# A change to a kernel

A Trainium2 kernel in Tile for eight cores. Each change is traced through the code before it is run; then its result is given, and at the end why.

## The inputs

From the reference program:

~~~python
kernel_name = 'mk_adj_resnorm_d2_adj_256_182b1b'
~~~

The reference program's inputs, by name, type and shape, before any split over the cores:

~~~text
x: bfloat16 [3327, 256]
adj: bfloat16 [3327, 3327]
L0_gnn_gat_W: bfloat16 [3, 256, 256]
L0_gnn_gat_a: bfloat16 [3, 512, 1]
L0_gnn_edge_Wih: bfloat16 [768, 256]
L0_gnn_edge_Whh: bfloat16 [768, 256]
L0_gnn_edge_bih: bfloat16 [768]
L0_gnn_edge_bhh: bfloat16 [768]
L0_gnn_node_Wih: bfloat16 [768, 256]
L0_gnn_node_Whh: bfloat16 [768, 256]
L0_gnn_node_bih: bfloat16 [768]
L0_gnn_node_bhh: bfloat16 [768]
L1_gnn_W: bfloat16 [4, 256, 64]
L1_gnn_a: bfloat16 [4, 128, 1]
~~~

## The kernel

This version passes the check below. Lines that stand in the diff are not repeated here, as marked.

~~~python
from contextlib import ExitStack
import numpy as np
import ml_dtypes
import concourse.bass as bass
import concourse.tile as tile
from concourse import mybir
from concourse.masks import make_identity
BF = mybir.dt.bfloat16
F32 = mybir.dt.float32
# ... lines 10 to 16 stand in the diff
B0 = -5.0
MAGIC = 12582912.0
def input_shard_spec():
    return {}
def bc(ap, shape):
    return ap.to_broadcast(shape)
def kernel(tc, ins, outs):
    nc = tc.nc
    V, S, G, T, SY = nc.vector, nc.scalar, nc.gpsimd, nc.tensor, nc.sync
    out = outs[0]
    adj, x_in = ins["adj"], ins["x"]
    pid = nc.partition_id()
    row0 = pid * NI
    tri = np.zeros((96, 480), np.float32)
    for h in range(3):
        for k2 in range(NB):
            for k in range(NB):
                w = max(k2 - k, 0)
                for g in range(4):
                    tri[h * NB + k2, h * 128 + g * NB + k] = w
                tri[h * NB + k2, 384 + h * NB + k] = w
    sel = np.zeros((96, 4), np.float32)
    sel2 = np.zeros((3, 384), np.float32)
    for h in range(3):
        sel[h * NB:(h + 1) * NB, h] = 1.0
        sel2[h, h * 128:(h + 1) * 128] = 1.0
    iot = np.broadcast_to(np.arange(NB, dtype=np.float32) + B0, (128, NB))
    c_tri = nc.inline_tensor(tri.astype(ml_dtypes.bfloat16), name="c_tri")
    c_sel = nc.inline_tensor(sel, name="c_sel")
    c_sel2 = nc.inline_tensor(sel2, name="c_sel2")
    c_iot = nc.inline_tensor(np.ascontiguousarray(iot).astype(ml_dtypes.bfloat16), name="c_iot")
    with ExitStack() as es_:
        sb = es_.enter_context(tc.sbuf_pool(name="sb", bufs=1))
        x1_ = ExitStack()
        p1 = x1_.enter_context(tc.sbuf_pool(name="p1", bufs=1))
        ident = sb.tile([128, 128], BF, name="ident")
        make_identity(nc, ident[:])
# ... lines 54 to 116 stand in the diff
        junk = p1.tile([128, D], F32, name="junk")
        for b in range(2):
            for w_ in range(2):
                for h in range(3):
                    V.tensor_tensor_reduce(out=junk[:], in0=W0[:, b, h, :], in1=a0[:, h, w_ * 256:(w_ + 1) * 256],
                                           scale=1.0, scalar=0.0, op0=ALU.mult, op1=ALU.add,
                                           accum_out=wa[:, b, w_ * 3 + h:w_ * 3 + h + 1])
        was = p1.tile([128, 2, 18], BF, name="was")
        wr = p1.tile([128, 2, 6], F32, name="wr")
        V.tensor_copy(was[:, :, 0:6], wa[:])
        V.tensor_tensor(out=wr[:], in0=wa[:], in1=was[:, :, 0:6], op=ALU.subtract)
        V.tensor_copy(was[:, :, 6:12], wr[:])
        V.tensor_tensor(out=wr[:], in0=wr[:], in1=was[:, :, 6:12], op=ALU.subtract)
        V.tensor_copy(was[:, :, 12:18], wr[:])
        xT = sb.tile([128, 2, NI], BF, name="xT")
        AT = sb.tile([128, NJ, NI], BF, name="AT")
        P = sb.tile([128, NJ, NI], BF, name="P")
        Z = sb.tile([128, NJ, NI], BF, name="Z")
        dbc = sb.tile([128, NI], BF, name="dbc")
        pzm = p1.tile([128, 4, 40], BF, name="pzm")
        PZ = p1.tile([128, NJ, 40], BF, name="PZ")
        E = sb.tile([128, NJ, 6], F32, name="E")
        em = sb.tile([128, 4, 6], F32, name="em")
        negc = sb.tile([128, 4], F32, name="negc")
        nsT = sb.tile([128, 2, NI], BF, name="nsT")
# ... lines 142 to 157 stand in the diff
            V.tensor_copy(us[:], up[:])
            V.tensor_tensor(out=u[:], in0=us[:, :, 0:6], in1=us[:, :, 6:12], op=ALU.add)
            V.tensor_tensor(out=u[:], in0=u[:], in1=us[:, :, 12:18], op=ALU.add)
            V.tensor_tensor(out=vv[:, :, 0, 0:3], in0=u[:, :, 0:3], in1=u[:, :, 3:6], op=ALU.subtract)
            V.tensor_tensor(out=vv[:, :, 0, 3:6], in0=u[:, :, 3:6], in1=u[:, :, 0:3], op=ALU.subtract)
            V.tensor_copy(vv[:, :, 1, 0:3], u[:, :, 3:6])
            V.tensor_copy(vv[:, :, 1, 3:6], u[:, :, 0:3])
            pz4 = pzm[:].rearrange("p t (w c) -> p t w c", w=2)
            V.memset(pzm[:], 0.0)
            V.memset(pz4[:, :, 0, 18:19], -1.0)
            V.memset(pz4[:, :, 1, 18:19], 1.0)
            for s_ in range(3):
                V.tensor_copy(pz4[:, :, :, 6 * s_:6 * s_ + 6], vv[:])
                if s_ < 2:
                    V.tensor_tensor(out=vv[:], in0=vv[:], in1=pz4[:, :, :, 6 * s_:6 * s_ + 6], op=ALU.subtract)
# ... lines 173 to 212 stand in the diff
            V.scalar_tensor_tensor(out=em[:], in0=em[:], scalar=0.2, in1=em[:], op0=ALU.mult, op1=ALU.max)
            gather(E, em, 6)
            nsp = [ps.tile([128, NI], F32, name=f"nsp{b}", tag=f"nsp{b}") for b in range(2)]
            for jt in range(NJ):
                for b in range(2):
                    T.matmul(nsp[b][:], lhsT=x[:, jt, b * 128:(b + 1) * 128], rhs=AT[:, jt, :], start=(jt == 0), stop=(jt == NJ - 1))
            for b in range(2):
                S.copy(nsT[:, b, :], nsp[b][:])
            for m in range(4):
                for b in range(2):
                    wp = ps.tile([128, 768], BF, name="wp", tag="tp", bufs=2)
                    for c in range(6):
                        T.transpose(wp[:, c * 128:(c + 1) * 128], WG[m][:, c, b * 128:(b + 1) * 128], ident[:])
                    S.copy(wT[m][:, b, :], wp[:])
            bp = ps.tile([128, 24], BF, name="bp", tag="mm", bufs=2)
            T.transpose(bp[:], braw[:], ident[0:24, 0:24])
            V.tensor_copy(bT[:], bp[:])
        x1_.close()
        x2_ = ExitStack()
        p2 = x2_.enter_context(tc.sbuf_pool(name="p2", bufs=1, reuse_waits="tile"))
        brz = sb.tile([128, 2, 4], F32, name="brz")
        for m in range(2):
            V.tensor_tensor(out=brz[:, m, :], in0=bT[:, 12 * m:12 * m + 4], in1=bT[:, 12 * m + 6:12 * m + 10], op=ALU.add)
        V.tensor_scalar(out=brz[:], in0=brz[:], scalar1=0.5, scalar2=None, op0=ALU.mult)
        wraw = p2.tile([128, 2, 264], BF, name="wraw")
        wext = sb.tile([128, 2, 265], BF, name="wext")
        wl = p2.tile([128, 2, 8], F32, name="wl")
        junk = p2.tile([128, 64], F32, name="junk2")
        for b in range(2):
            V.tensor_copy(wraw[:, b, 0:256], W1[:, b, :, :].rearrange("p h o -> p (h o)"))
            for w_ in range(2):
                for h in range(4):
                    V.tensor_tensor_reduce(out=junk[:, 0:64], in0=W1[:, b, h, :], in1=a1[:, h, 64 * w_:64 * w_ + 64],
                                           scale=1.0, scalar=0.0, op0=ALU.mult, op1=ALU.add,
                                           accum_out=wl[:, b, 4 * w_ + h:4 * w_ + h + 1])
        V.tensor_copy(wraw[:, :, 256:264], wl[:])
        onm = sb.tile([128, 128], BF, name="onm")
        V.memset(onm[:], 1.0 / 256)
        V.memset(wext[:, :, 264:265], 1.0 / 256)
        OHV = p2.tile([128, 3, 28, NB], BF, name="OHV")
        eqk = p2.tile([128, 3, NJ, NB], BF, name="eqk")
        OHS = p2.tile([128, NJ, 3 * NB], BF, name="OHS")
        OHT = [p2.tile([128, 7, 128], BF, name=f"OHT{h}") for h in range(3)]
        Th = [p2.tile([128, NI], BF, name=f"Th{h}") for h in range(3)]
        rdb = [p2.tile([128, NI], F32, name=f"rdb{h}") for h in range(3)]
        numT = p2.tile([128, 3, 2, NI], BF, name="numT")
        supT = p2.tile([128, 2, NI], BF, name="supT")
        yE = p2.tile([128, 2, NI], F32, name="yE")
        yT = sb.tile([128, 2, NI], BF, name="yT")
        def gru(ps, src, m, pre):
            wi, wh = wT[2 * m], wT[2 * m + 1]
            trz = p2.tile([128, 4, NI], BF, name=pre + "trz")
            nn = p2.tile([128, 2, NI], BF, name=pre + "nn")
            u1 = p2.tile([128, 2, NI], F32, name=pre + "u1")
            def mm(dst, w, rhs, c, st, sp):
                for b in range(2):
                    T.matmul(dst, lhsT=w[:, b, c * 128:(c + 1) * 128], rhs=rhs[:, b, :], start=st and b == 0, stop=sp and b == 1)
            for c in range(4):
                pp = ps.tile([128, NI], F32, name="gp", tag="gp", bufs=2)
                mm(pp[:], wh, xT, c, True, False)
                mm(pp[:], wi, src, c, False, True)
                S.activation(out=trz[:, c, :], in_=pp[:], func=AF.Tanh, scale=0.5, bias=brz[:, m, c:c + 1])
            for c in range(2):
                pg = ps.tile([128, NI], F32, name="gp", tag="gp", bufs=2)
                mm(pg[:], wh, xT, 4 + c, True, True)
                V.tensor_scalar(out=u1[:, c, :], in0=pg[:], scalar1=bT[:, 12 * m + 10 + c:12 * m + 11 + c], scalar2=0.5, op0=ALU.add, op1=ALU.mult)
                V.scalar_tensor_tensor(out=u1[:, c, :], in0=trz[:, c, :], scalar=1.0, in1=u1[:, c, :], op0=ALU.add, op1=ALU.mult)
                pi = ps.tile([128, NI], F32, name="gp", tag="gp", bufs=2)
                mm(pi[:], wi, src, 4 + c, True, True)
                V.tensor_tensor(out=u1[:, c, :], in0=u1[:, c, :], in1=pi[:], op=ALU.add)
                S.activation(out=nn[:, c, :], in_=u1[:, c, :], func=AF.Tanh, bias=bT[:, 12 * m + 4 + c:12 * m + 5 + c])
            w_ = p2.tile([128, 2, NI], BF, name=pre + "w")
            V.tensor_tensor(out=w_[:], in0=xT[:], in1=nn[:], op=ALU.subtract)
            V.scalar_tensor_tensor(out=w_[:], in0=trz[:, 2:4, :], scalar=1.0, in1=w_[:], op0=ALU.add, op1=ALU.mult)
            V.scalar_tensor_tensor(out=w_[:], in0=w_[:], scalar=0.5, in1=nn[:], op0=ALU.mult, op1=ALU.add)
            return w_
        kf = p2.tile([128, 3, NJ], F32, name="kf")
        ff = p2.tile([128, 3, NJ], F32, name="ff")
        kb = p2.tile([128, 3, NJ], BF, name="kb")
        vb = p2.tile([128, 3, NJ], BF, name="vb")
        Ep = E[:, :, 0:3].rearrange("p t c -> p c t")
        with tc.psum_pool(name="ps2", bufs=1) as ps:
            V.tensor_scalar(out=kf[:], in0=Ep, scalar1=1.0 / BW, scalar2=MAGIC, op0=ALU.mult, op1=ALU.add)
            V.tensor_scalar(out=kf[:], in0=kf[:], scalar1=MAGIC, scalar2=B0, op0=ALU.subtract, op1=ALU.max)
            V.tensor_scalar(out=kf[:], in0=kf[:], scalar1=B0 + NB - 1, scalar2=None, op0=ALU.min)
            V.tensor_copy(kb[:], kf[:])
            V.scalar_tensor_tensor(out=ff[:], in0=kf[:], scalar=-BW, in1=Ep, op0=ALU.mult, op1=ALU.add)
            V.tensor_scalar(out=ff[:], in0=ff[:], scalar1=BW / 2 + 0.5, scalar2=-BW / 2 - 0.5, op0=ALU.min, op1=ALU.max)
            S.activation(out=vb[:], in_=ff[:], func=AF.Exp)
            V.memset(OHV[:, :, 26:28, :], 0.0)
            for j0, j1 in ((0, 8), (8, 16), (16, 26)):
                n_ = j1 - j0
                sh = [128, 3, n_, NB]
                q_ = eqk[:, :, j0:j1, :]
                V.tensor_tensor(out=q_, in0=iota[:].unsqueeze(1).unsqueeze(1).to_broadcast(sh), in1=kb[:, :, j0:j1].unsqueeze(3).to_broadcast(sh), op=ALU.is_equal)
                v_ = vb[:, :, j0:j1].unsqueeze(3).to_broadcast(sh)
                V.tensor_tensor(out=OHS[:, j0:j1, :].rearrange("p t (h k) -> p h t k", h=3), in0=q_, in1=v_, op=ALU.mult)
                G.tensor_tensor(out=OHV[:, :, j0:j1, :], in0=q_, in1=v_, op=ALU.mult)
            sp = ps.tile([96, NI], F32, name="sp", tag="m0")
            for jt in range(NJ):
                T.matmul(sp[:], lhsT=OHS[:, jt, :], rhs=P[:, jt, :], start=(jt == 0), stop=(jt == NJ - 1))
            for h in range(3):
                op_ = ps.tile([128, 7, 128], BF, name="op_", tag="ph", bufs=2)
                for g in range(7):
                    T.transpose(op_[:, g, :], OHV[:, h, 4 * g:4 * g + 4, :].rearrange("p t k -> p (t k)"), ident[:])
                S.copy(OHT[h][:], op_[:])
            ind = p2.tile([96, NI], BF, name="ind")
            V.tensor_scalar(out=ind[:], in0=sp[:], scalar1=0.0, scalar2=None, op0=ALU.is_gt)
            for h in range(3):
                cp = ps.tile([128, NI], F32, name="cp", tag="gp", bufs=2)
                T.matmul(cp[:], lhsT=tri_s[:, h * 128:(h + 1) * 128], rhs=ind[:], start=True, stop=True)
                S.activation(out=Th[h][:], in_=cp[:], func=AF.Exp, scale=-BW)
            cp = ps.tile([128, NI], F32, name="cp", tag="gp", bufs=2)
            T.matmul(cp[0:96, :], lhsT=tri_s[:, 384:480], rhs=ind[:], start=True, stop=True)
            t96 = p2.tile([96, NI], F32, name="t96")
            S.activation(out=t96[:], in_=cp[0:96, :], func=AF.Exp, scale=-BW)
            V.tensor_tensor(out=t96[:], in0=t96[:], in1=sp[:], op=ALU.mult)
            dn = ps.tile([128, NI], F32, name="dn", tag="gp", bufs=2)
            T.matmul(dn[0:3, :], lhsT=sel_s[:, 0:3], rhs=t96[:], start=True, stop=True)
            rden = p2.tile([3, NI], F32, name="rden")
            V.tensor_scalar(out=rden[:], in0=dn[0:3, :], scalar1=1e-30, scalar2=3.0, op0=ALU.max, op1=ALU.mult)
            V.reciprocal(rden[:], rden[:])
            for h in range(3):
                rp = ps.tile([128, NI], F32, name="rp", tag="gp", bufs=2)
                T.matmul(rp[:], lhsT=sel2_s[:, h * 128:(h + 1) * 128], rhs=rden[:], start=True, stop=True)
                S.copy(rdb[h][:], rp[:])
            for h in range(3):
                npz = [ps.tile([128, NI], F32, name=f"np{b}", tag=f"m{b}") for b in range(2)]
                for k in range(13):
                    ph = ps.tile([128, 2, 512], F32, name="ph", tag="ph", bufs=2)
                    for q in range(2):
                        jt = 2 * k + q
                        g = 32 * (jt % 4)
                        T.matmul(ph[:, q, 0:NI], lhsT=OHT[h][g:g + 32, jt // 4, :], rhs=Th[h][g:g + 32, :], start=True, stop=True)
                    phs = p2.tile([128, 2, NI], BF, name="phs", tag="phs", bufs=3)
                    S.copy(phs[:], ph[:, :, 0:NI])
                    B = p2.tile([128, 2, NI], BF, name="B", tag="B", bufs=3)
                    V.tensor_tensor(out=B[:], in0=phs[:], in1=AT[:, 2 * k:2 * k + 2, :], op=ALU.mult)
                    for q in range(2):
                        jt = 2 * k + q
                        for b in range(2):
                            T.matmul(npz[b][:], lhsT=x[:, jt, b * 128:(b + 1) * 128], rhs=B[:, q, :], start=(jt == 0), stop=(jt == NJ - 1))
                for b in range(2):
                    V.tensor_tensor(out=numT[:, h, b, :], in0=npz[b][:], in1=rdb[h][:], op=ALU.mult)
            we = gru(ps, nsT, 0, "e")
            V.tensor_tensor(out=yE[:], in0=we[:], in1=dbc[:].unsqueeze(1).to_broadcast([128, 2, NI]), op=ALU.mult)
            V.tensor_tensor(out=yE[:], in0=yE[:], in1=xT[:], op=ALU.add)
            cw = ps.tile([128, 264], F32, name="cw", tag="gp", bufs=2)
            for b in range(2):
                T.matmul(cw[:], lhsT=onm[:], rhs=wraw[:, b, :], start=(b == 0), stop=(b == 1))
            for b in range(2):
                V.tensor_tensor(out=wext[:, b, 0:264], in0=wraw[:, b, :], in1=cw[:], op=ALU.subtract)
            for ob in range(2):
                su = ps.tile([128, NI], F32, name="su", tag="gp", bufs=2)
                for h in range(3):
                    for b in range(2):
                        T.matmul(su[:], lhsT=W0[:, b, h, ob * 128:(ob + 1) * 128], rhs=numT[:, h, b, :], start=(h == 0 and b == 0), stop=(h == 2 and b == 1))
                S.copy(supT[:, ob, :], su[:])
            wn = gru(ps, supT, 1, "n")
            yf = p2.tile([128, 2, NI], F32, name="yf")
            V.tensor_tensor(out=yf[:], in0=wn[:], in1=dbc[:].unsqueeze(1).to_broadcast([128, 2, NI]), op=ALU.mult)
# ... lines 374 to 379 stand in the diff
        PL = p3.tile([128, NJ, 268], BF, name="PL")
        gbc = p3.tile([128, 4, NI], BF, name="gbc")
# ... lines 382 to 411 stand in the diff
            V.tensor_scalar(out=sc[:], in0=sv[:], scalar1=60.0, scalar2=-60.0, op0=ALU.min, op1=ALU.max)
            dd = p3.tile([128, 4, 4], F32, name="dd")
            S.activation(out=dd[:], in_=sc[:, :, 4:8], func=AF.Exp, scale=0.2)
            gr = p3.tile([128, 4, 4], BF, name="gr")
            S.activation(out=gr[:], in_=sc[:, :, 0:4], func=AF.Exp, scale=-0.8)
            rr = p3.tile([128, 4, 4], F32, name="rr")
# ... lines 418 to 427 stand in the diff
            gather(PL, pl, 268)
# ... lines 429 to 442 stand in the diff
            S.activation(out=rall[:], in_=rall[:], func=AF.Exp, scale=0.8)
            acc = [ps.tile([128, 260], F32, name=f"acc{t}", tag=f"a{t}") for t in range(4)]
            for jt in range(NJ):
                M_ = p3.tile([128, 4, NI], BF, name="M_", tag="M_", bufs=3)
                for h in range(4):
# ... lines 448 to 477 stand in the diff
            [SY, S][r % 2].dma_start(out=out[r * NI:r * NI + 384, :].rearrange("(t p) d -> p t d", p=128), in_=OUT[:, 3 * r:3 * r + 3, :])
        ot4 = out[0:7 * NI, :].rearrange("(r c) d -> r c d", c=NI)
        S.dma_start(out=ot4[:, 384:400, :], in_=OUT[0:112, 24, :])
        S.dma_start(out=out[7 * NI + 384:7 * NI + 400, :], in_=OUT[112:128, 24, :])
        SY.dma_start(out=ot4[:, 400:416, :], in_=OUT[0:112, 25, :])
        SY.dma_start(out=out[7 * NI + 400:N, :], in_=OUT[112:127, 25, :])
~~~

## The check

Each version is built for the chip and then run in the instruction-level simulator with its race detector on. The run must end, and the outputs must be finite and agree with the reference within bounds. A version can fail by a data race, a semaphore race, a deadlock, NaN or inf, wrong values, a read of memory that it has not written, or a refusal by the build. The simulator fills memory that was never written with NaN and refuses most reads of bytes that still belong to an earlier tile. Tile gives a tile its slot at its first write; tiles of one tag take their slots in the order in which the code first writes them, while other ready work may be reordered; a deadlock over slots is found when the kernel is built.

## Change 1, to the kernel above

~~~diff
--- before.py
+++ after.py
@@ -10,7 +10,7 @@
 ALU = mybir.AluOpType
 AF = mybir.ActivationFunctionType
 N, D, NI, NJ = 3327, 256, 416, 26
-IT = [(0, 128), (128, 128), (256, 128), (384, 32)]
+IT = [0, 128, 256, 288]
 GROUPS = [list(range(8))]
 NB = 32
 BW = 72.0
@@ -54,63 +54,65 @@
         invid = sb.tile([128, 128], BF, name="invid")
         ones = p1.tile([128, 128], BF, name="ones")
         V.memset(ones[:], 1.0)
+        warm = p1.tile([128, NI], BF, name="warm")
+        V.memset(warm[:], 0.5)
         xl = p1.tile([128, 4, D], BF, name="xl")
-        V.memset(xl[:, 3, :], 0.0)
-        SY.dma_start(out=xl[:, 0:3, :], in_=x_in[bass.ds(row0, 384), :].rearrange("(t p) d -> p t d", p=128))
-        S.dma_start(out=xl[0:31, 3, :], in_=x_in[bass.ds(row0 + 384, 31), :])
+        A = p1.tile([128, 4, 3328], BF, name="A")
+        G.memset(xl[:, 3, :], 0.0)
+        G.memset(A[:, 3, :], 0.0)
+        G.memset(A[:, 0:3, 3327:3328], 0.0)
         last = (row0 + 415) % N
-        S.dma_start(out=xl[31:32, 3, :], in_=x_in[bass.ds(last, 1), :])
         W0 = sb.tile([128, 2, 3, D], BF, name="W0")
         a0 = p1.tile([128, 3, 512], BF, name="a0")
+        SY.dma_start(out=a0[:], in_=ins["L0_gnn_gat_a"].rearrange("h k o -> (h k o)").unsqueeze(0).to_broadcast([128, 1536]).rearrange("p (h k) -> p h k", h=3))
         for h in range(3):
             SY.dma_start(out=W0[:, :, h, :], in_=ins["L0_gnn_gat_W"][h].rearrange("(b p) o -> p b o", p=128))
-        S.dma_start(out=a0[:], in_=ins["L0_gnn_gat_a"].rearrange("h k o -> (h k o)").unsqueeze(0).to_broadcast([128, 1536]).rearrange("p (h k) -> p h k", h=3))
-        A = p1.tile([128, 4, 3328], BF, name="A")
-        V.memset(A[:, :, 3327:3328], 0.0)
+        SY.dma_start(out=xl[:, 0:3, :], in_=x_in[bass.ds(row0, 384), :].rearrange("(t p) d -> p t d", p=128))
+        SY.dma_start(out=xl[0:31, 3, :], in_=x_in[bass.ds(row0 + 384, 31), :])
+        SY.dma_start(out=xl[31:32, 3, :], in_=x_in[bass.ds(last, 1), :])
         for t in range(3):
-            [SY, S, SY][t].dma_start(out=A[:, t, 0:N], in_=adj[bass.ds(row0 + t * 128, 128), :])
-        S.dma_start(out=A[0:31, 3, 0:N], in_=adj[bass.ds(row0 + 384, 31), :])
-        S.dma_start(out=A[31:32, 3, 0:N], in_=adj[bass.ds(last, 1), :])
+            SY.dma_start(out=A[:, t, 0:N], in_=adj[bass.ds(row0 + t * 128, 128), :])
+        SY.dma_start(out=A[0:31, 3, 0:N], in_=adj[bass.ds(row0 + 384, 31), :])
+        SY.dma_start(out=A[31:32, 3, 0:N], in_=adj[bass.ds(last, 1), :])
         x = sb.tile([128, NJ, D], BF, name="x")
-        V.memset(x[96:128, 25, :], 0.0)
+        G.memset(x[96:128, 25, :], 0.0)
         for r in range(8):
             SY.dma_start(out=x[:, 3 * r:3 * r + 3, :], in_=x_in[r * NI:r * NI + 384, :].rearrange("(t p) d -> p t d", p=128))
         xt4 = x_in[0:7 * NI, :].rearrange("(r c) d -> r c d", c=NI)
-        S.dma_start(out=x[0:112, 24, :], in_=xt4[:, 384:400, :])
-        S.dma_start(out=x[112:128, 24, :], in_=x_in[7 * NI + 384:7 * NI + 400, :])
-        S.dma_start(out=x[0:112, 25, :], in_=xt4[:, 400:416, :])
-        S.dma_start(out=x[112:127, 25, :], in_=x_in[7 * NI + 400:N, :])
+        SY.dma_start(out=x[0:112, 24, :], in_=xt4[:, 384:400, :])
+        SY.dma_start(out=x[112:128, 24, :], in_=x_in[7 * NI + 384:7 * NI + 400, :])
+        SY.dma_start(out=x[0:112, 25, :], in_=xt4[:, 400:416, :])
+        SY.dma_start(out=x[112:127, 25, :], in_=x_in[7 * NI + 400:N, :])
+        iota = sb.tile([128, NB], BF, name="iota")
+        SY.dma_start(out=iota[:], in_=c_iot[:])
         tri_s = sb.tile([96, 480], BF, name="tri_s")
-        S.dma_start(out=tri_s[:], in_=c_tri[:])
-        sel_s = sb.tile([96, 4], F32, name="sel_s")
-        S.dma_start(out=sel_s[:], in_=c_sel[:])
-        sel2_s = sb.tile([3, 384], F32, name="sel2_s")
-        S.dma_start(out=sel2_s[:], in_=c_sel2[:])
-        iota = sb.tile([128, NB], BF, name="iota")
-        S.dma_start(out=iota[:], in_=c_iot[:])
+        SY.dma_start(out=tri_s[:], in_=c_tri[:])
         gn = ["L0_gnn_edge_Wih", "L0_gnn_edge_Whh", "L0_gnn_node_Wih", "L0_gnn_node_Whh"]
         gb = ["L0_gnn_edge_bih", "L0_gnn_edge_bhh", "L0_gnn_node_bih", "L0_gnn_node_bhh"]
         WG = []
+        braw = p1.tile([24, 128], BF, name="braw")
         for m, n_ in enumerate(gn):
             w = p1.tile([128, 6, D], BF, name=f"wg{m}")
             SY.dma_start(out=w[:], in_=ins[n_].rearrange("(c p) d -> p c d", p=128))
+            SY.dma_start(out=braw[6 * m:6 * m + 6, :], in_=ins[gb[m]].rearrange("(c p) -> c p", p=128))
             WG.append(w)
-        braw = p1.tile([24, 128], BF, name="braw")
-        for m, n_ in enumerate(gb):
-            S.dma_start(out=braw[6 * m:6 * m + 6, :], in_=ins[n_].rearrange("(c p) -> c p", p=128))
+        sel_s = sb.tile([96, 4], F32, name="sel_s")
+        SY.dma_start(out=sel_s[:], in_=c_sel[:])
+        sel2_s = sb.tile([3, 384], F32, name="sel2_s")
+        SY.dma_start(out=sel2_s[:], in_=c_sel2[:])
         W1 = sb.tile([128, 2, 4, 64], BF, name="W1")
         for h in range(4):
-            S.dma_start(out=W1[:, :, h, :], in_=ins["L1_gnn_W"][h].rearrange("(b p) o -> p b o", p=128))
+            SY.dma_start(out=W1[:, :, h, :], in_=ins["L1_gnn_W"][h].rearrange("(b p) o -> p b o", p=128))
         a1 = sb.tile([128, 4, 128], BF, name="a1")
-        S.dma_start(out=a1[:], in_=ins["L1_gnn_a"].rearrange("h k o -> (h k o)").unsqueeze(0).to_broadcast([128, 512]).rearrange("p (h k) -> p h k", h=4))
+        SY.dma_start(out=a1[:], in_=ins["L1_gnn_a"].rearrange("h k o -> (h k o)").unsqueeze(0).to_broadcast([128, 512]).rearrange("p (h k) -> p h k", h=4))
         def gather(dst, mine, fdim, pl=None):
             with tc.collective(replica_groups=GROUPS, shared_outs=[dst[:]], sems=1) as cc:
                 (r,) = cc.sems
                 tot = cc.remote_dma_broadcast_einops(
                     dst[:, 0:24, :].rearrange("p (r t) f -> p r (t f)", t=3),
                     mine[:, 0:3, :].rearrange("p t f -> p (t f)"), remote_sem=r, repeat="R p f -> S p R f")
-                tot += cc.remote_dma_broadcast_einops(dst[:, 24, :], mine[0:16, 3, :], remote_sem=r, repeat="R p f -> S (R p) f")
-                tot += cc.remote_dma_broadcast_einops(dst[:, 25, :], mine[16:32, 3, :], remote_sem=r, repeat="R p f -> S (R p) f")
+                tot += cc.remote_dma_broadcast_einops(dst[:, 24, :], mine[96:112, 3, :], remote_sem=r, repeat="R p f -> S (R p) f")
+                tot += cc.remote_dma_broadcast_einops(dst[:, 25, :], mine[112:128, 3, :], remote_sem=r, repeat="R p f -> S (R p) f")
                 cc.wait_inc(r, tot, acquire=[dst[:]])
         V.tensor_scalar(out=invid[:], in0=ident[:], scalar1=-1.0, scalar2=1.0, op0=ALU.mult, op1=ALU.add)
         wa = p1.tile([128, 2, 6], F32, name="wa")
@@ -142,16 +144,19 @@
         wT = [sb.tile([128, 2, 768], BF, name=f"wT{m}") for m in range(4)]
         bT = sb.tile([128, 24], F32, name="bT")
         with tc.psum_pool(name="ps1", bufs=1) as ps:
-            for t, (i0, n) in enumerate(IT):
-                tp = ps.tile([128, 2, NI], BF, name="tp", tag="tp", bufs=2)
-                for b in range(2):
-                    T.transpose(tp[:, b, 0:n], xl[0:n, t, b * 128:(b + 1) * 128], ident[0:n, 0:n])
-                S.copy(xT[:, :, i0:i0 + n], tp[:, :, 0:n])
+            wu = ps.tile([128, NI], F32, name="wu", tag="mm", bufs=2)
+            for _ in range(14):
+                T.matmul(wu[:], lhsT=warm[:, 0:128], rhs=warm[:], start=True, stop=True)
+            tp = ps.tile([128, 2, NI], BF, name="tp", tag="tp", bufs=2)
+            for t in range(4):
+                n = 128 if t < 3 else 32
+                for b in range(2):
+                    T.transpose(tp[:, b, 128 * t:128 * t + n], xl[:, t, b * 128:(b + 1) * 128], ident[:, 0:n])
+            S.copy(xT[:], tp[:])
             up = ps.tile([128, 4, 18], F32, name="up", tag="mm", bufs=2)
-            V.memset(up[:], 0.0)
-            for t, (i0, n) in enumerate(IT):
-                for b in range(2):
-                    T.matmul(up[0:n, t, :], lhsT=xT[:, b, i0:i0 + n], rhs=was[:, b, :], start=(b == 0), stop=(b == 1))
+            for t, i0 in enumerate(IT):
+                for b in range(2):
+                    T.matmul(up[:, t, :], lhsT=xT[:, b, i0:i0 + 128], rhs=was[:, b, :], start=(b == 0), stop=(b == 1))
             us = p1.tile([128, 4, 18], F32, name="us")
             u = p1.tile([128, 4, 6], F32, name="u")
             vv = p1.tile([128, 4, 2, 6], F32, name="vv")
@@ -173,40 +178,42 @@
             gather(PZ, pzm, 40)
             dg = p1.tile([128, 4, 128], BF, name="dg")
             dps = ps.tile([128, NI], F32, name="dps", tag="mm", bufs=2)
-            for t, (i0, n) in enumerate(IT):
+            G.memset(dg[:, 3, :], 0.0)
+            for t in range(4):
+                i0, n = 128 * t, (128 if t < 3 else 32)
                 blk = A[0:n, t, bass.ds(row0 + i0, n)]
                 V.tensor_tensor(out=dg[0:n, t, 0:n], in0=blk, in1=ident[0:n, 0:n], op=ALU.mult)
                 V.tensor_tensor(out=blk, in0=blk, in1=invid[0:n, 0:n], op=ALU.mult)
-                T.matmul(dps[:, i0:i0 + n], lhsT=ones[0:n, :], rhs=dg[0:n, t, 0:n], start=True, stop=True)
+                T.matmul(dps[:, i0:i0 + n], lhsT=ones[:], rhs=dg[:, t, 0:n], start=True, stop=True)
             S.copy(dbc[:], dps[:])
             Atl = p1.tile([128, 4, 2, 128], BF, name="Atl")
-            for t, (i0, n) in enumerate(IT):
-                V.tensor_copy(Atl[0:n, t, :, :].rearrange("p w (r c) -> p w r c", c=16),
-                              A[0:n, t, :].rearrange("p (r c) -> p r c", c=NI)[:, :, 384:416].rearrange("p r (w c) -> p w r c", w=2))
+            for t in range(4):
+                G.tensor_copy(Atl[:, t, :, :].rearrange("p w (r c) -> p w r c", c=16),
+                              A[:, t, :].rearrange("p (r c) -> p r c", c=NI)[:, :, 384:416].rearrange("p r (w c) -> p w r c", w=2))
             pzp = ps.tile([128, 4, 20], F32, name="pzp", tag="pzp")
-            V.memset(pzp[:], 0.0)
-            def acols(t, n, jt):
+            def acols(t, jt):
                 if jt < 24:
                     r, tt = divmod(jt, 3)
                     c = r * NI + tt * 128
-                    return A[0:n, t, c:c + 128]
-                return Atl[0:n, t, jt - 24, :]
+                    return A[:, t, c:c + 128]
+                return Atl[:, t, jt - 24, :]
             for k in range(13):
                 tp = ps.tile([128, 2, NI], BF, name="tp", tag="tp", bufs=2)
                 for q in range(2):
-                    for t, (i0, n) in enumerate(IT):
-                        T.transpose(tp[:, q, i0:i0 + n], acols(t, n, 2 * k + q), ident[0:n, 0:n])
+                    for t in range(4):
+                        n = 128 if t < 3 else 32
+                        T.transpose(tp[:, q, 128 * t:128 * t + n], acols(t, 2 * k + q), ident[:, 0:n])
                 js = slice(2 * k, 2 * k + 2)
                 S.copy(AT[:, js, :], tp[:])
                 V.tensor_scalar(out=P[:, js, :], in0=AT[:, js, :], scalar1=0.0, scalar2=None, op0=ALU.is_gt)
                 V.tensor_scalar(out=Z[:, js, :], in0=AT[:, js, :], scalar1=0.0, scalar2=None, op0=ALU.not_equal)
             for jt in range(NJ):
                 for w_, M_ in enumerate((P, Z)):
-                    for t, (i0, n) in enumerate(IT):
-                        T.matmul(pzp[0:n, t, 0:19], lhsT=M_[:, jt, i0:i0 + n], rhs=PZ[:, jt, 20 * w_:20 * w_ + 19],
+                    for t, i0 in enumerate(IT):
+                        T.matmul(pzp[:, t, 0:19], lhsT=M_[:, jt, i0:i0 + 128], rhs=PZ[:, jt, 20 * w_:20 * w_ + 19],
                                  start=(jt == 0 and w_ == 0 and t == 0), stop=(jt == NJ - 1 and w_ == 1), skip_group_check=True)
             es = p1.tile([128, 4, 20], F32, name="es")
-            V.tensor_copy(es[:], pzp[:])
+            V.tensor_copy(es[:, :, 0:19], pzp[:, :, 0:19])
             V.tensor_tensor(out=em[:], in0=es[:, :, 0:6], in1=es[:, :, 6:12], op=ALU.add)
             V.tensor_tensor(out=em[:], in0=em[:], in1=es[:, :, 12:18], op=ALU.add)
             V.tensor_copy(negc[:], es[:, :, 18])
@@ -374,6 +381,8 @@
             V.tensor_tensor(out=yT[:], in0=yf[:], in1=yE[:], op=ALU.add)
         x2_.close()
         p3 = es_.enter_context(tc.sbuf_pool(name="p3", bufs=1, reuse_waits="tile"))
+        mhalf = p3.tile([128, 4], F32, name="mhalf")
+        V.memset(mhalf[:], -0.5)
         sq = p3.tile([128, 2, NI], BF, name="sq")
         V.tensor_tensor(out=sq[:], in0=yT[:], in1=yT[:], op=ALU.mult)
         pl = p3.tile([128, 4, 268], BF, name="pl")
@@ -382,30 +391,25 @@
         x1 = p3.tile([128, 4, D], F32, name="x1")
         selfw = p3.tile([128, 4, 4], F32, name="selfw")
         om = p3.tile([128, 4, D], BF, name="om")
-        V.memset(om[:], 0.0)
-        V.memset(pl[:], 0.0)
         sraw = p3.tile([128, 4, 9], F32, name="sraw")
-        V.memset(sraw[:], 0.0)
         ex2 = p3.tile([128, 4], F32, name="ex2")
-        V.memset(ex2[:], 1.0)
         with tc.psum_pool(name="ps3", bufs=1) as ps:
             whp = [ps.tile([128, 265], F32, name=f"whp{t}", tag=f"a{t}") for t in range(4)]
             exp_ = ps.tile([128, 4], F32, name="exp_", tag="m", bufs=1)
-            for t, (i0, n) in enumerate(IT):
-                for b in range(2):
-                    T.matmul(whp[t][0:n, :], lhsT=yT[:, b, i0:i0 + n], rhs=wext[:, b, :], start=(b == 0), stop=(b == 1))
-                for b in range(2):
-                    T.matmul(exp_[0:n, t:t + 1], lhsT=sq[:, b, i0:i0 + n], rhs=onm[:, 0:1], start=(b == 0), stop=(b == 1))
-                V.tensor_copy(sraw[0:n, t, :], whp[t][0:n, 256:265])
-                V.tensor_copy(ex2[0:n, t:t + 1], exp_[0:n, t:t + 1])
+            for t, i0 in enumerate(IT):
+                for b in range(2):
+                    T.matmul(whp[t][:, :], lhsT=yT[:, b, i0:i0 + 128], rhs=wext[:, b, :], start=(b == 0), stop=(b == 1))
+                for b in range(2):
+                    T.matmul(exp_[:, t:t + 1], lhsT=sq[:, b, i0:i0 + 128], rhs=onm[:, 0:1], start=(b == 0), stop=(b == 1))
+                V.tensor_copy(sraw[:, t, :], whp[t][:, 256:265])
+                V.tensor_copy(ex2[:, t:t + 1], exp_[:, t:t + 1])
             mean = sraw[:, :, 8]
             rstd = p3.tile([128, 4], F32, name="rstd")
             tmp = p3.tile([128, 4], F32, name="tmp")
             V.tensor_tensor(out=tmp[:], in0=mean, in1=mean, op=ALU.mult)
             V.tensor_tensor(out=tmp[:], in0=ex2[:], in1=tmp[:], op=ALU.subtract)
             V.tensor_scalar(out=tmp[:], in0=tmp[:], scalar1=0.0, scalar2=1e-5, op0=ALU.max, op1=ALU.add)
-            S.activation(out=rstd[:], in_=tmp[:], func=AF.Ln)
-            S.activation(out=rstd[:], in_=rstd[:], func=AF.Exp, scale=-0.5)
+            G.tensor_tensor(out=rstd[:], in0=tmp[:], in1=mhalf[:], op=ALU.pow)
             sv = p3.tile([128, 4, 8], F32, name="sv")
             V.tensor_tensor(out=sv[:], in0=sraw[:, :, 0:8], in1=rstd[:].unsqueeze(2).to_broadcast([128, 4, 8]), op=ALU.mult)
             sc = p3.tile([128, 4, 8], F32, name="sc")
@@ -418,10 +422,10 @@
             S.activation(out=rr[:], in_=sc[:, :, 4:8], func=AF.Exp, scale=0.8)
             scl = p3.tile([128, 4, 4], F32, name="scl")
             V.tensor_tensor(out=scl[:], in0=dd[:], in1=rstd[:].unsqueeze(2).to_broadcast([128, 4, 4]), op=ALU.mult)
-            for t, (i0, n) in enumerate(IT):
-                V.tensor_tensor(out=pl[0:n, t, 0:260].rearrange("p (h o) -> p h o", o=65)[:, :, 0:64],
-                                in0=whp[t][0:n, 0:256].rearrange("p (h o) -> p h o", o=64),
-                                in1=scl[0:n, t, :].unsqueeze(2).to_broadcast([n, 4, 64]), op=ALU.mult)
+            for t, i0 in enumerate(IT):
+                V.tensor_tensor(out=pl[:, t, 0:260].rearrange("p (h o) -> p h o", o=65)[:, :, 0:64],
+                                in0=whp[t][:, 0:256].rearrange("p (h o) -> p h o", o=64),
+                                in1=scl[:, t, :].unsqueeze(2).to_broadcast([128, 4, 64]), op=ALU.mult)
             V.tensor_copy(pl[:, :, 0:260].rearrange("p t (h o) -> p t h o", o=65)[:, :, :, 64], dd[:])
             V.tensor_copy(pl[:, :, 260:264], sv[:, :, 4:8])
             V.tensor_tensor(out=pl[:, :, 264:268], in0=sv[:, :, 4:8], in1=pl[:, :, 260:264], op=ALU.subtract)
@@ -429,14 +433,15 @@
             V.tensor_tensor(out=selfw[:], in0=gr[:], in1=rr[:], op=ALU.max)
             for h in range(4):
                 gp = ps.tile([128, NI], F32, name="gp", tag="m2", bufs=2)
-                for t, (i0, n) in enumerate(IT):
-                    T.matmul(gp[:, i0:i0 + n], lhsT=gr[0:n, t, h:h + 1].to_broadcast([n, 128]), rhs=ident[0:n, 0:n], start=True, stop=True)
+                for t in range(4):
+                    o0, n = (128 * t, 128) if t < 3 else (384, 32)
+                    T.matmul(gp[:, o0:o0 + n], lhsT=gr[:, t, h:h + 1].to_broadcast([128, 128]), rhs=ident[:, 128 - n:128], start=True, stop=True)
                 S.copy(gbc[:, h, :], gp[:])
-            for t, (i0, n) in enumerate(IT):
+            for t, i0 in enumerate(IT):
                 xp = ps.tile([128, D], BF, name="xp", tag="m2", bufs=2)
                 for b in range(2):
-                    T.transpose(xp[0:n, b * 128:(b + 1) * 128], yT[:, b, i0:i0 + n], ident[:])
-                V.tensor_scalar(out=x1[0:n, t, :], in0=xp[0:n, :], scalar1=sraw[0:n, t, 8:9], scalar2=rstd[0:n, t:t + 1], op0=ALU.subtract, op1=ALU.mult)
+                    T.transpose(xp[:, b * 128:(b + 1) * 128], yT[:, b, i0:i0 + 128], ident[:])
+                V.tensor_scalar(out=x1[:, t, :], in0=xp[:, :], scalar1=sraw[:, t, 8:9], scalar2=rstd[:, t:t + 1], op0=ALU.subtract, op1=ALU.mult)
             rall = p3.tile([128, NJ, 4], F32, name="rall")
             V.tensor_tensor(out=rall[:], in0=PL[:, :, 260:264], in1=PL[:, :, 264:268], op=ALU.add)
             V.tensor_scalar(out=rall[:], in0=rall[:], scalar1=60.0, scalar2=-60.0, op0=ALU.min, op1=ALU.max)
@@ -448,30 +453,30 @@
                     V.tensor_scalar(out=M_[:, h, :], in0=gbc[:, h, :], scalar1=rall[:, jt, h:h + 1], scalar2=None, op0=ALU.max)
                 B1 = p3.tile([128, 4, NI], BF, name="B1", tag="B1", bufs=3)
                 V.tensor_tensor(out=B1[:], in0=M_[:], in1=Z[:, jt, :].unsqueeze(1).to_broadcast([128, 4, NI]), op=ALU.mult)
-                for t, (i0, n) in enumerate(IT):
+                for t, i0 in enumerate(IT):
                     for h in range(4):
-                        T.matmul(acc[t][0:n, 65 * h:65 * h + 65], lhsT=B1[:, h, i0:i0 + n], rhs=PL[:, jt, 65 * h:65 * h + 65],
+                        T.matmul(acc[t][:, 65 * h:65 * h + 65], lhsT=B1[:, h, i0:i0 + 128], rhs=PL[:, jt, 65 * h:65 * h + 65],
                                  start=(jt == 0 and h == 0), stop=(jt == NJ - 1), skip_group_check=True)
-            for t, (i0, n) in enumerate(IT):
+            for t, i0 in enumerate(IT):
                 st = p3.tile([128, 4, 65], F32, name="st", tag="st", bufs=2)
-                V.tensor_tensor(out=st[0:n], in0=pl[0:n, t, 0:260].rearrange("p (h o) -> p h o", o=65),
-                                in1=selfw[0:n, t, :].unsqueeze(2).to_broadcast([n, 4, 65]), op=ALU.mult)
-                V.tensor_tensor(out=st[0:n], in0=st[0:n], in1=acc[t][0:n, :].rearrange("p (h o) -> p h o", o=65), op=ALU.add)
+                V.tensor_tensor(out=st[:], in0=pl[:, t, 0:260].rearrange("p (h o) -> p h o", o=65),
+                                in1=selfw[:, t, :].unsqueeze(2).to_broadcast([128, 4, 65]), op=ALU.mult)
+                V.tensor_tensor(out=st[:], in0=st[:], in1=acc[t][:, :].rearrange("p (h o) -> p h o", o=65), op=ALU.add)
                 rc = p3.tile([128, 4], F32, name="rc", tag="rc", bufs=2)
-                V.reciprocal(rc[0:n], st[0:n, :, 64])
+                V.reciprocal(rc[:], st[:, :, 64])
                 z = p3.tile([128, 4, 64], F32, name="z", tag="z", bufs=2)
-                V.tensor_tensor(out=z[0:n], in0=st[0:n, :, 0:64], in1=rc[0:n].unsqueeze(2).to_broadcast([n, 4, 64]), op=ALU.mult)
-                zz = z[0:n].rearrange("p h o -> p (h o)")
-                V.tensor_tensor(out=zz, in0=zz, in1=x1[0:n, t, :], op=ALU.add)
+                V.tensor_tensor(out=z[:], in0=st[:, :, 0:64], in1=rc[:].unsqueeze(2).to_broadcast([128, 4, 64]), op=ALU.mult)
+                zz = z[:].rearrange("p h o -> p (h o)")
+                V.tensor_tensor(out=zz, in0=zz, in1=x1[:, t, :], op=ALU.add)
                 bs = p3.tile([128, 6], F32, name="bs", tag="bs", bufs=2)
                 ba = p3.tile([128, 2], F32, name="ba", tag="ba", bufs=2)
-                V.bn_stats(bs[0:n], zz)
-                V.bn_aggr(ba[0:n], bs[0:n])
+                V.bn_stats(bs[:], zz)
+                V.bn_aggr(ba[:], bs[:])
                 rs = p3.tile([128, 1], F32, name="rs", tag="rs", bufs=2)
-                V.tensor_scalar(out=rs[0:n], in0=ba[0:n, 1:2], scalar1=1e-5, scalar2=None, op0=ALU.add)
-                S.activation(out=rs[0:n], in_=rs[0:n], func=AF.Ln)
-                S.activation(out=rs[0:n], in_=rs[0:n], func=AF.Exp, scale=-0.5)
-                V.tensor_scalar(out=om[0:n, t, :], in0=zz, scalar1=ba[0:n, 0:1], scalar2=rs[0:n], op0=ALU.subtract, op1=ALU.mult)
+                V.tensor_scalar(out=rs[:], in0=ba[:, 1:2], scalar1=1e-5, scalar2=None, op0=ALU.add)
+                S.activation(out=rs[:], in_=rs[:], func=AF.Ln)
+                S.activation(out=rs[:], in_=rs[:], func=AF.Exp, scale=-0.5)
+                V.tensor_scalar(out=om[:, t, :], in0=zz, scalar1=ba[:, 0:1], scalar2=rs[:], op0=ALU.subtract, op1=ALU.mult)
         OUT = p3.tile([128, NJ, D], BF, name="OUT")
         gather(OUT, om, D)
         for r in range(8):
~~~

### Trace

1. Inventory, in diff order.
 - `IT` becomes start columns `[0, 128, 256, 288]`; the last block overlaps the third.
 - Loads: a new `warm` tile; `xl`, `A` and `x` memsets move to G; every printed load is now on SY, and some are reordered. `gather` takes tile 3 from partitions 96:112 and 112:128.
 - ps1: warm-up matmuls into `wu` (tag "mm"); one `tp` for all of `xT`; `up` in full blocks with no memset.
 - Diagonal block: `dg[:, 3, :]` zeroed, `Atl` copied by G, full-partition transposes, `pzp` without its memset, `es` copied for 0:19 only.
 - p3/ps3: `mhalf`, a pow on G, memsets of `om`, `pl`, `sraw` and `ex2` removed, all blocks 128 rows, `gp` with `ident[:, 128-n:128]`.

2. Row layout. For results the fourth block holds nodes 288..415 on partitions 0..127, so partition 96 is node 384, 111 is 399, 112 is 400 and 127 is 415. `gather` sends `mine[96:112, 3, :]` to slot 24 and `mine[112:128, 3, :]` to slot 25. Slot 24 needs nodes 384..399 and slot 25 needs 400..415, which agrees. The gathered sources are `pzm`, `em`, `pl` and `om`. Does each use the new layout? `pzm` comes from `up`, with `lhsT=xT[:, b, i0:i0 + 128]`; `em` from `pzp`, with `lhsT=M_[:, jt, i0:i0 + 128]`; `pl` from `whp`; `om` from `acc`, `pl`, `x1` and `selfw`. All use `i0=288` for t=3. No source is left in the old layout.

3. Inputs `xl` and `A` keep the old layout: tile 3 has nodes 384..415 on partitions 0..31. Their transposes are written at `128 * t`, so t=3 lands at 384:416 with n=32. The product `in.T @ ident[:, 0:32]` picks rows 0..31. Could rows 32..127 bring NaN through 0 times NaN? `G.memset(xl[:, 3, :], 0.0)` and `G.memset(A[:, 3, :], 0.0)` cover them. Column 3327 of tiles 0..2 is set by the third memset, and the DMAs fill 0:3327. Everything read is finite.

4. Transpose shapes: in [128,128], identity [128,32], out [128,32]. The contraction is 128 on both sides and the output is 128 by 32, bf16 as the input is. The Trainium skill (TensorE, Part 4) gives a transpose as a matmul `out = in.T @ identity`; it states no rule that the identity be square. Innermost runs of 128 and 32 are even and start at multiples of 4 bytes (384*2 = 768; second plane at 832), so the paired-word writes stay in place. Whether the builder has a further shape check is not visible.

5. Load order. The memsets on G precede the overlapping DMAs in the code, so tracked write-after-write waits hold SY. Does G wait on SY before those memsets? They are first writes in p1 and sb, so there is no cycle. `last` for pid 7 is 3327 % 3327 = 0, unchanged. `braw` is allocated before the loop, and rows 6m..6m+5 cover 24. `iota`, `tri_s`, `sel_s` and `sel2_s` are all still loaded under the same names.

6. ps1 banks: mm 2, tp 2, pzp 1, nsp0 and nsp1 2, total 7 of 8. Tag "mm" is first written in the order wu, up, dps, bp. `wu` has no reader, but its release follows its 14 matmuls. `dps` takes its slot. `up` is free after the `us` copy, before `bp`. `warm` is read as [128,128] and [128,416] after its memset, and adds 832 bytes with ample room. No slot cycle arises.

7. `up` without memset. For t=0, b=0 starts and b=1 adds; t=1 starts again, clearing bits but leaving t=0's finished data (the PSUM page says bits are cleared, not data). t=3 likewise. All 128 rows by 72 columns are written before `us` reads them.

8. `pzp` without memset: is a stale bit possible? The only start is jt=0, w_=0, t=0, and it writes all four quadrants, so the whole bank's bits are cleared. Then t=1, 2 and 3 overwrite columns 20:39, 40:59 and 60:79. w_=1 adds, a middle jt=12 adds, and jt=25 closes. TensorE writes land in issue order. Column 19 of each group is never written; the new `V.tensor_copy(es[:, :, 0:19], pzp[:, :, 0:19])` avoids it, and later reads stop at `es[:, :, 18]`.

9. Diagonal. t=3 has i0=384, n=32; the largest column end is 2912+416 = 3328, inside `A`. `dg[0:32, 3, 0:32]` is written, and the matmul reads `dg[:, 3, 0:32]` on 128 rows, where the G memset leaves zeros. t=0..2 write all rows. `dps` columns 0..415 are complete; each start keeps the earlier columns' data.

10. `Atl` on G reads SBUF only, 128 rows, three free dims of 2, 8 and 16. It follows V's in-place write of `blk` at a register offset. That crosses from V to G, and Tile adds the dependency through the tile history, as T's reads of `A` also need. Memory is legal, since GpSimd may not touch PSUM and none is used.

11. pow: `G.tensor_tensor(out=rstd[:], in0=tmp[:], in1=mhalf[:], op=ALU.pow)`. All operands are fp32 [128,4] in SBUF. `tmp` is at least 1e-5 and `mhalf` is set to -0.5 by V. The value equals the Ln/Exp form. The Trainium skill does not say whether GpSimd has pow; this is a residual risk.

12. Removed memsets in p3. `sraw[:, t, :]` and `ex2[:, t:t+1]` are written on 128 rows for t=0..3. In `pl`, four heads' 64 columns come from `whp`, the column at 64 of each 65 from `dd`, then 260:264 and 264:268, so all 268 are written. `om[:, t, :]` is complete at the end. `exp_` uses one column per closed group. Banks are a0..a3, m, m2 twice, making 7.

13. `gp`: for t=3, `o0, n = 384, 32` and rhs is `ident[:, 96:128]`, so output column j gives `gr[96+j, 3, h]`, node 384+j. For t=0 the slice is 0:128. This matches the new layout. Lines 418 to 427 are printed in the hunk in part; `gr`, `rr` and `dd` are whole tiles.

14. Main loop. `acc[t][:, 65h:65h+65]` starts at jt=0, h=0 per bank, and h=1..3 meet clear bits. `B1[:, h, 288:416]` is in range. `st`, `rc`, `z`, `bs`, `ba` and `rs` are all full-row. The V operations take at most one PSUM input each: `whp`, `exp_`, `xp` or `acc`. Rows 0..95 of tile 3 are valid duplicates that are not sent.

15. Weighing: no fault was found. The riskiest new accesses are the full-partition reads of tile 3, closed by `G.memset(A[:, 3, :], 0.0)`, and the tail rows, closed by `mine[96:112, 3, :]`. What remains uncertain is builder acceptance of the non-square identity and of pow on G. The forecast is a pass.

Verdict before the run: it passes the check (chance of passing: 84 in 100).

### Result

The version passed the check.

## Why change 1 passed

A near version read memory that it had not written, or went out of bounds:

~~~text
concourse.bass_interp.WorkerFailure: Worker process crashed during simulation: 1 (exit code 1), 2 (exit code 1), 3 (exit code 1), 4 (exit code 1), 5 (exit code 1), 6 (exit code 1), 7 (exit code 1), 8 (exit code 1)
Worker 1 raised RuntimeError: Attempt to read data for psum tensor pzp_299 (id: 5) accessed memory that's partially uninitialized
(The other workers' errors are in this exception's `raised`, and on stderr.)
~~~

From that version to this one:

~~~diff
--- before.py
+++ after.py
@@ -214,5 +214,5 @@
                                  start=(jt == 0 and w_ == 0 and t == 0), stop=(jt == NJ - 1 and w_ == 1), skip_group_check=True)
             es = p1.tile([128, 4, 20], F32, name="es")
-            V.tensor_copy(es[:], pzp[:])
+            V.tensor_copy(es[:, :, 0:19], pzp[:, :, 0:19])
             V.tensor_tensor(out=em[:], in0=es[:, :, 0:6], in1=es[:, :, 6:12], op=ALU.add)
             V.tensor_tensor(out=em[:], in0=em[:], in1=es[:, :, 12:18], op=ALU.add)
~~~

The version holds because nothing reads a PSUM byte that lost its fill and that no matmul writes. The change drops `V.memset(pzp[:], 0.0)` from `pzp`, a `[128, 4, 20]` tile. The matmuls write only `pzp[:, t, 0:19]`, so column 19 of each of the four groups is never written. `V.tensor_copy(es[:, :, 0:19], pzp[:, :, 0:19])` leaves it out, and later reads of `es` end at `es[:, :, 18]`.

The near version differs in that one line. Its `V.tensor_copy(es[:], pzp[:])` took column 19 too, and its message names the tensor: "psum tensor pzp_299 (id: 5) accessed memory that's partially uninitialized". In the kernel before the change the memset protected the same full copy.

The rule against reading unwritten memory comes from the check and the message. The rows are complete because all four blocks now write 128 partitions, the last with `i0` 288. The single start (`jt == 0 and w_ == 0 and t == 0`) clears the bank's bits on all four quadrants, as the Trainium skill's PSUM page states for trn2, so the first write to each later group overwrites.

The new row layout is kept whole by `mine[96:112, 3, :]` and `mine[112:128, 3, :]`, which send nodes 384..399 and 400..415. Input rows 32..127 of tile 3 are zeroed by the `G.memset` lines.

The trace in hindsight. The forecast was right. Step 8 decided it: it found that column 19 of `pzp` is unwritten, that the new copy skips it, and that reads of `es` stop at 18. Steps 2, 3, 7, 12 and 13 close the row layout and the other removed fills. One remark in the trace is false: step 13 says that lines 418 to 427 are printed in part, but the hunk `@@ -418,10 +422,10 @@` prints all ten. Its finding on `gp` stands. The result settles two doubts for the build and simulator: the `[128, 32]` identity of step 4, and `ALU.pow` on G in step 11. It does not settle either for a chip. Steps 4 and 11 left these two open.

To carry over. When a memset of a PSUM tile is removed, compare the columns and partitions that the matmuls write with those that every later copy reads, padding columns included.
